# A change to a kernel

A Trainium2 kernel in Tile for eight cores. Each change is traced through the code before it is run; then its result is given, and at the end why.

## The inputs

From the reference program:

~~~python
kernel_name = 'mk_xattn_ffn_d1_seqx_r8_8b2222'
~~~

The reference program's inputs, by name, type and shape, before any split over the cores:

~~~text
x: bfloat16 [8, 128, 128]
ctx_1024: bfloat16 [8, 120, 128]
L0_xattn_Wq: bfloat16 [128, 128]
L0_xattn_bq: bfloat16 [128]
L0_xattn_Wk: bfloat16 [128, 128]
L0_xattn_bk: bfloat16 [128]
L0_xattn_Wv: bfloat16 [128, 128]
L0_xattn_bv: bfloat16 [128]
L0_ffn_gate_w: bfloat16 [8, 128]
L0_ffn_w1: bfloat16 [8, 512, 128]
L0_ffn_w2: bfloat16 [8, 128, 512]
L0_ffn_w3: bfloat16 [8, 512, 128]
~~~

## The kernel

This version passes the check below.

~~~python
import math
import concourse.bass as bass
import concourse.tile as tile
from concourse import mybir
from concourse.libnrt import PhysicalAddress, get_dma_mask_from_physical, logical_to_physical_core_id
BF16 = mybir.dt.bfloat16
F32 = mybir.dt.float32
ALU = mybir.AluOpType
ACT = mybir.ActivationFunctionType
ENG = mybir.EngineType
ALL = ("core_a", "core_b", "hbm")
LOW = ("core_b", "hbm")
GROUP = [list(range(8))]
POOL = [ENG.Pool]
S = 128
SK = 120
D = 128
E = 8
HC = 4
NP = 4
def die_targets(arm):
    base = arm.logical - arm.logical % 8
    die = arm.logical % 8 // 4 * 4
    cores = [logical_to_physical_core_id(base + die + r, arm.node_id_4) for r in range(4)]
    masks = {get_dma_mask_from_physical(int(arm) % 128, c) for c in cores}
    assert len(masks) == 1
    return masks.pop(), cores
def input_shard_spec():
    return {
        "x": (ALL, None, None),
        "ctx_1024": (ALL, None, None),
        "L0_ffn_w1": (None, LOW, None),
        "L0_ffn_w2": (None, None, LOW),
        "L0_ffn_w3": (None, LOW, None),
    }
def kernel(tc: tile.TileContext, ins: dict, outs: list) -> None:
    nc = tc.nc
    out = outs[0]
    x = ins["x"][0]
    ctx = ins["ctx_1024"][0]
    col = lambda ap: ap.rearrange("(p o) -> p o", o=1)
    row = lambda ap: ap.rearrange("(o f) -> o f", o=1)
    scale = 1.0 / math.sqrt(D)
    rows2 = lambda ap: ap.rearrange("j r f -> (j r) f").rearrange("(i q c) f -> q i (c f)", q=128, c=2)
    with tc.sbuf_pool(name="sb", bufs=1) as sb, tc.sbuf_pool(name="wk", bufs=3) as wk, \
            tc.psum_pool(name="ps", bufs=2) as pp, \
            tc.manual_schedule(engines={ENG.DVE, ENG.Activation, ENG.PE, ENG.Pool, ENG.SP}):
        def load(eng, shape, src, name):
            t = sb.tile(shape, BF16, name=name)
            eng.dma_start(out=t[:], in_=src)
            return t
        def ps(shape, dt, name, tag):
            return pp.tile(shape, dt, name=name, tag=tag)
        wq_ = load(nc.sync, [D, D], ins["L0_xattn_Wq"][:, :], "wqw")
        ctxn = load(nc.sync, [SK, D], ctx, "ctxn")
        xn = load(nc.sync, [S, D], x, "xn")
        wk_ = load(nc.sync, [D, D], ins["L0_xattn_Wk"][:, :], "wkw")
        wn = {}
        wsrc = [rows2(ins[f"L0_ffn_w{n}"]) for n in (1, 3, 2)]
        for h in range(2):
            for m in range(3):
                wn[m, h] = load(nc.sync, [128, 2, 2 * D], wsrc[m][:, 2 * h:2 * h + 2, :], f"wn{m}{h}")
        nc.scalar.preload_act_table_set("natural_log_exp_and_others")
        ident = sb.tile([128, 128], BF16, name="ident")
        nc.vector.memset(ident[:], 0.0)
        ones = sb.tile([128, 128], BF16, name="ones")
        nc.vector.memset(ones[:], 1.0)
        eps = sb.tile([128, 1], F32, name="eps")
        nc.vector.memset(eps[:], 1e-5)
        nc.gpsimd.affine_select(out=ident[:], in_=ident[:], compare_op=ALU.not_equal, fill=1.0,
                                base=0, pattern=[[-1, 128]], channel_multiplier=1)
        bk_ = load(nc.gpsimd, [D, 1], col(ins["L0_xattn_bk"][:]), "bk")
        bq_ = load(nc.gpsimd, [D, 1], col(ins["L0_xattn_bq"][:]), "bq")
        wv_ = load(nc.gpsimd, [D, D], ins["L0_xattn_Wv"][:, :], "wvw")
        bv_ = load(nc.gpsimd, [1, D], row(ins["L0_xattn_bv"][:]), "bv")
        gw = load(nc.gpsimd, [E, D], ins["L0_ffn_gate_w"][:, :], "gw")
        cen = sb.tile([128, 128], BF16, name="cen")
        nc.vector.tensor_scalar(cen[:], ident[:], -1.0 / D, None, ALU.add)
        identf = sb.tile([128, 128], F32, name="identf")
        nc.vector.tensor_copy(identf[:], ident[:])
        pwq = ps([D, D], F32, "pwq", "A")
        nc.tensor.matmul(pwq[:], lhsT=cen[:], rhs=wq_[:], start=True, stop=True)
        wqc = sb.tile([D, D], BF16, name="wqc")
        nc.scalar.copy(wqc[:], pwq[:])
        pct = ps([D, SK], BF16, "pct", "B")
        nc.tensor.transpose(pct[:], ctxn[:], ident[:SK, :SK])
        ctxT = sb.tile([D, SK], BF16, name="ctxT")
        nc.vector.tensor_copy(ctxT[:], pct[:])
        pxt = ps([D, S], BF16, "pxt", "A")
        nc.tensor.transpose(pxt[:], xn[:], ident[:])
        xT = sb.tile([D, S], BF16, name="xT")
        nc.vector.tensor_copy(xT[:], pxt[:])
        pk = ps([D, SK], F32, "pk", "B")
        nc.tensor.matmul(pk[:], lhsT=wk_[:], rhs=ctxT[:], start=True, stop=True)
        kT = sb.tile([D, SK], BF16, name="kT")
        nc.scalar.activation(kT[:], pk[:], ACT.Identity, bias=bk_[:])
        pq = ps([D, S], F32, "pq", "A")
        nc.tensor.matmul(pq[:], lhsT=wqc[:], rhs=xT[:], start=True, stop=True)
        st = sb.tile([S, 6], F32, name="st")
        nc.vector.bn_stats(st[:], xn[:])
        mv = sb.tile([S, 2], F32, name="mv")
        nc.vector.bn_aggr(mv[:], st[:])
        bqb = sb.tile([D, S], BF16, name="bqb")
        nc.vector.tensor_scalar(bqb[:], ones[:], bq_[:], None, ALU.mult)
        qT = sb.tile([D, S], BF16, name="qT")
        nc.vector.tensor_copy(qT[:], pq[:])
        lnv = sb.tile([S, 1], F32, name="lnv")
        nc.scalar.activation(lnv[:], mv[:, 1:2], ACT.Ln, bias=eps[:])
        std = sb.tile([S, 1], F32, name="std")
        nc.scalar.activation(std[:], lnv[:], ACT.Exp, scale=0.5)
        rstd = sb.tile([S, 1], F32, name="rstd")
        nc.scalar.activation(rstd[:], lnv[:], ACT.Exp, scale=-0.5)
        pb = ps([S, SK], F32, "pb", "B")
        nc.tensor.matmul(pb[:], lhsT=bqb[:], rhs=kT[:], start=True, stop=True)
        beta = sb.tile([S, SK], F32, name="beta")
        nc.scalar.activation(beta[:], pb[:], ACT.Copy, scale=std[:])
        nrs = sb.tile([S, 1], F32, name="nrs")
        nc.vector.tensor_scalar(nrs[:], rstd[:], -scale, None, ALU.mult)
        psc = ps([S, SK], F32, "psc", "A")
        nc.tensor.matmul(psc[:], lhsT=qT[:], rhs=kT[:], start=True, stop=True)
        s = sb.tile([S, SK], F32, name="s")
        nmax = sb.tile([S, 1], F32, name="nmax")
        nc.vector.tensor_tensor_reduce(out=s[:], in0=psc[:], in1=beta[:], scale=nrs[:], scalar=1e30,
                                       op0=ALU.add, op1=ALU.min, accum_out=nmax[:])
        pexp = sb.tile([S, SK], BF16, name="pexp")
        ssum = sb.tile([S, 1], F32, name="ssum")
        nc.scalar.activation(pexp[:], s[:], ACT.Exp, bias=nmax[:], scale=-1.0, accum_out=ssum[:])
        wtp, mine = [], []
        for i in range(NP):
            wtp.append(ps([128, 3, 2, 128], BF16, f"wt{i}", "CD"[i % 2]))
            mine.append(sb.tile([128, 768], BF16, name=f"mine{i}"))
        def wtrans(i, m):
            src = wn[m, i // 2][:, i % 2, :]
            for c in range(2):
                nc.tensor.transpose(wtp[i][:, m, c, :], src[:, c * D:(c + 1) * D], ident[:])
        def evac13(i):
            nc.scalar.copy(mine[i][:, :512].rearrange("p (m f c) -> p m c f", m=2, c=2), wtp[i][:, 0:2])
        def evac2(i):
            nc.vector.tensor_copy(mine[i][:, 512:], wtp[i][:, 2].rearrange("p c f -> p (c f)"))
        for m in range(2):
            wtrans(0, m)
            wtrans(1, m)
        pv = ps([SK, D], F32, "pv", "B")
        nc.tensor.matmul(pv[:], lhsT=ctxT[:], rhs=wv_[:], start=True, stop=False)
        nc.tensor.matmul(pv[:], lhsT=ones[0:1, :SK], rhs=bv_[:], start=False, stop=True)
        v = sb.tile([SK, D], BF16, name="v")
        nc.scalar.copy(v[:], pv[:])
        wtrans(0, 2)
        wtrans(1, 2)
        evac13(0)
        evac2(0)
        rs = sb.tile([S, 1], F32, name="rs")
        nc.vector.reciprocal(rs[:], ssum[:])
        ppt = ps([SK, S], BF16, "ppt", "A")
        nc.tensor.transpose(ppt[:], pexp[:], ident[:])
        pT = sb.tile([SK, S], BF16, name="pT")
        nc.vector.tensor_copy(pT[:], ppt[:])
        evac13(1)
        evac2(1)
        wtrans(2, 0)
        wtrans(3, 0)
        po = ps([S, D], F32, "po", "B")
        nc.tensor.matmul(po[:], lhsT=pT[:], rhs=v[:], start=True, stop=True)
        for m in range(1, 3):
            wtrans(2, m)
            wtrans(3, m)
        x1 = sb.tile([S, D], F32, name="x1")
        nc.vector.scalar_tensor_tensor(x1[:], po[:], rs[:], xn[:], ALU.mult, ALU.add)
        st2 = sb.tile([S, 6], F32, name="st2")
        nc.vector.bn_stats(st2[:], x1[:])
        mv2 = sb.tile([S, 2], F32, name="mv2")
        nc.vector.bn_aggr(mv2[:], st2[:])
        lnv2 = sb.tile([S, 1], F32, name="lnv2")
        nc.scalar.activation(lnv2[:], mv2[:, 1:2], ACT.Ln, bias=eps[:])
        rstd2 = sb.tile([S, 1], F32, name="rstd2")
        nc.scalar.activation(rstd2[:], lnv2[:], ACT.Exp, scale=-0.5)
        evac13(2)
        evac2(2)
        x2 = sb.tile([S, D], BF16, name="x2")
        nc.vector.tensor_scalar(x2[:], x1[:], mv2[:, 0:1], rstd2[:], ALU.subtract, ALU.mult)
        px2 = ps([D, S], BF16, "px2", "A")
        nc.tensor.transpose(px2[:], x2[:], ident[:])
        evac13(3)
        evac2(3)
        x2T = sb.tile([D, S], BF16, name="x2T")
        nc.vector.tensor_copy(x2T[:], px2[:])
        warm = sb.tile([S, 1], F32, name="warm")
        nc.scalar.activation(warm[:], rstd2[:], ACT.Silu)
        every = [sb.tile([128, HC, 768], BF16, name=f"every{j}") for j in range(NP)]
        with tc.collective(replica_groups=GROUP, shared_outs=[t[:] for t in every], sems=NP) as cc:
            for arm in tc.SwitchCoreId(POOL, n=128):
                slot = arm.logical % 4
                mask, cores = die_targets(arm)
                for j in range(NP):
                    cc.remote_dma_fused([bass.RemoteDMATransfer(
                        dma_engine_mask=mask, srcs=[bass.Src(mine[j][:])],
                        dsts=[bass.Dst(every[j][:, slot, :], rid=PhysicalAddress.from_phys(c).rid,
                                       pnc=PhysicalAddress.from_phys(c).pnc, write_sem=cc.sems[j].sem)
                              for c in cores])])
            for j in range(NP):
                cc.wait_inc(cc.sems[j], 64, acquire=[every[j][:]])
        x2f = sb.tile([S, D], F32, name="x2f")
        nc.vector.tensor_scalar(x2f[:], x1[:], mv2[:, 0:1], rstd2[:], ALU.subtract, ALU.mult)
        px2f = ps([D, S], F32, "px2f", "D")
        nc.tensor.transpose(px2f[:], x2f[:], identf[:])
        x2fT = sb.tile([D, S], F32, name="x2fT")
        nc.vector.tensor_copy(x2fT[:], px2f[:])
        pgw = ps([D, E], BF16, "pgw", "D")
        nc.tensor.transpose(pgw[:], gw[:], ident[:E, :E])
        gwT = sb.tile([D, E], F32, name="gwT")
        nc.scalar.copy(gwT[:], pgw[:])
        pg = ps([S, E], F32, "pg", "D")
        nc.tensor.matmul(pg[:], lhsT=x2fT[:], rhs=gwT[:], start=True, stop=True)
        g = sb.tile([S, E], F32, name="g")
        nc.vector.tensor_copy(g[:], pg[:])
        top = sb.tile([S, 8], F32, name="top")
        nc.vector.max(top[:], g[:])
        df = sb.tile([S, 1], F32, name="df")
        nc.vector.tensor_scalar(df[:], top[:, 0:1], top[:, 1:2], None, ALU.subtract)
        th = sb.tile([S, 1], F32, name="th")
        def up_w(e, hc, m):
            o = (m * 2 + e % 2) * 128
            return every[e // 2][:, hc, o:o + 128]
        def down_w(e, hc):
            w = every[e // 2][:, hc, 512:].rearrange("p (c i q) -> p i q c", c=2, i=2)
            return w[:, e % 2]
        def up(e):
            h1 = ps([128, HC, S], F32, "h1", "A")
            h3 = ps([128, HC, S], F32, "h3", "B")
            for hc in range(HC):
                nc.tensor.matmul(h1[:, hc, :], lhsT=up_w(e, hc, 0), rhs=x2T[:], start=True, stop=True)
            for hc in range(HC):
                nc.tensor.matmul(h3[:, hc, :], lhsT=up_w(e, hc, 1), rhs=x2T[:], start=True, stop=True)
            av = wk.tile([128, HC, S], BF16, name="av")
            nc.scalar.activation(av[:], h1[:], ACT.Silu)
            gt = wk.tile([128, HC, S], BF16, name="gt")
            nc.vector.tensor_mul(gt[:], av[:], h3[:])
            return gt
        def down(e, gt):
            y = ps([S, D], F32, "y", "CD"[e % 2])
            for hc in range(HC):
                nc.tensor.matmul(y[:], lhsT=gt[:, hc, :], rhs=down_w(e, hc),
                                 start=(hc == 0), stop=(hc == HC - 1))
            return y
        acc = [x1]
        def combine(e, y):
            last = e == E - 1
            nxt = sb.tile([S, D], BF16 if last else F32, name=f"acc{e}")
            if e < E - 2:
                yc = wk.tile([S, D], F32, name="yc")
                nc.scalar.activation(yc[:], y[:], ACT.Copy, scale=comb[:, e:e + 1])
                nc.gpsimd.tensor_add(nxt[:], yc[:], acc[0][:])
            else:
                nc.vector.scalar_tensor_tensor(nxt[:], y[:], comb[:, e:e + 1], acc[0][:], ALU.mult, ALU.add)
            acc[0] = nxt
        gt = up(0)
        nc.scalar.activation(th[:], df[:], ACT.Tanh, scale=0.5)
        wlo = sb.tile([S, 1], F32, name="wlo")
        nc.gpsimd.tensor_scalar(wlo[:], th[:], -0.5, 0.5, ALU.mult, ALU.add)
        ca = sb.tile([S, E], F32, name="ca")
        nc.gpsimd.tensor_scalar(ca[:], g[:], top[:, 0:1], th[:], ALU.is_ge, ALU.mult)
        cb = sb.tile([S, E], F32, name="cb")
        nc.gpsimd.tensor_scalar(cb[:], g[:], top[:, 1:2], wlo[:], ALU.is_ge, ALU.mult)
        comb = sb.tile([S, E], F32, name="comb")
        nc.gpsimd.tensor_add(comb[:], ca[:], cb[:])
        for e in range(E):
            nxt = up(e + 1) if e + 1 < E else None
            combine(e, down(e, gt))
            gt = nxt
        allo = sb.tile([64, 8, 2 * D], BF16, name="allo")
        with tc.collective(replica_groups=GROUP, shared_outs=[allo[:]], sems=1, stream="out") as cc:
            inc = cc.remote_dma_broadcast_einops(allo[:], acc[0][:], remote_sem=cc.sems[0],
                                                 repeat="R (p c) f -> S p R (c f)", sizes={"c": 2})
            cc.wait_inc(cc.sems[0], inc, acquire=[allo[:]])
        nc.sync.dma_start(out=out.rearrange("b (p c) d -> p b (c d)", c=2), in_=allo[:])
~~~

## The check

Each version is built for the chip and then run in the instruction-level simulator with its race detector on. The run must end, and the outputs must be finite and agree with the reference within bounds. A version can fail by a data race, a semaphore race, a deadlock, NaN or inf, wrong values, a read of memory that it has not written, or a refusal by the build. The simulator fills memory that was never written with NaN and refuses most reads of bytes that still belong to an earlier tile. Tile gives a tile its slot at its first write; tiles of one tag take their slots in the order in which the code first writes them, while other ready work may be reordered; a deadlock over slots is found when the kernel is built. The race detector takes semaphore waits and drains, with what follows from them, as order. Queue order serves between TensorE's matmuls and transposes, except in the row-tile case below; on another engine it does not order a compute instruction's write after an earlier compute instruction's read, whatever the distance. It also counts as data races, when nothing orders them, two engines on one PSUM bank and 32-partition quadrant, reads included; two matmuls from different row tiles of one tiling mode into one bank and quadrant; and two Pool instructions in which different Q7 cores both read or both write the same 16 partitions, the cores being counted from each operand's start partition. A wait on an engine's compute instruction covers its earlier compute instructions. Most reads of SBUF or PSUM bytes last written under another tensor's name are refused, padding included.

## Change 1, to the kernel above

~~~diff
--- before.py
+++ after.py
@@ -9,7 +9,6 @@
 ACT = mybir.ActivationFunctionType
 ENG = mybir.EngineType
 ALL = ("core_a", "core_b", "hbm")
-LOW = ("core_b", "hbm")
 GROUP = [list(range(8))]
 POOL = [ENG.Pool]
 S = 128
@@ -17,21 +16,17 @@
 D = 128
 E = 8
 HC = 4
-NP = 4
-def die_targets(arm):
-    base = arm.logical - arm.logical % 8
-    die = arm.logical % 8 // 4 * 4
-    cores = [logical_to_physical_core_id(base + die + r, arm.node_id_4) for r in range(4)]
-    masks = {get_dma_mask_from_physical(int(arm) % 128, c) for c in cores}
-    assert len(masks) == 1
-    return masks.pop(), cores
+HP = 2
+def sibling(arm):
+    core = logical_to_physical_core_id(arm.logical ^ 1, arm.node_id_4)
+    return get_dma_mask_from_physical(int(arm) % 128, core), PhysicalAddress.from_phys(core)
 def input_shard_spec():
     return {
         "x": (ALL, None, None),
         "ctx_1024": (ALL, None, None),
-        "L0_ffn_w1": (None, LOW, None),
-        "L0_ffn_w2": (None, None, LOW),
-        "L0_ffn_w3": (None, LOW, None),
+        "L0_ffn_w1": (None, "hbm", None),
+        "L0_ffn_w2": (None, None, "hbm"),
+        "L0_ffn_w3": (None, "hbm", None),
     }
 def kernel(tc: tile.TileContext, ins: dict, outs: list) -> None:
     nc = tc.nc
@@ -41,7 +36,9 @@
     col = lambda ap: ap.rearrange("(p o) -> p o", o=1)
     row = lambda ap: ap.rearrange("(o f) -> o f", o=1)
     scale = 1.0 / math.sqrt(D)
-    rows2 = lambda ap: ap.rearrange("j r f -> (j r) f").rearrange("(i q c) f -> q i (c f)", q=128, c=2)
+    wsrc = [ins["L0_ffn_w1"].rearrange("e (q c) f -> q e (c f)", c=2),
+            ins["L0_ffn_w3"].rearrange("e (q c) f -> q e (c f)", c=2),
+            ins["L0_ffn_w2"].rearrange("e d h -> d e h")]
     with tc.sbuf_pool(name="sb", bufs=1) as sb, tc.sbuf_pool(name="wk", bufs=3) as wk, \
             tc.psum_pool(name="ps", bufs=2) as pp, \
             tc.manual_schedule(engines={ENG.DVE, ENG.Activation, ENG.PE, ENG.Pool, ENG.SP}):
@@ -56,8 +53,7 @@
         xn = load(nc.sync, [S, D], x, "xn")
         wk_ = load(nc.sync, [D, D], ins["L0_xattn_Wk"][:, :], "wkw")
         wn = {}
-        wsrc = [rows2(ins[f"L0_ffn_w{n}"]) for n in (1, 3, 2)]
-        for h in range(2):
+        for h in range(4):
             for m in range(3):
                 wn[m, h] = load(nc.sync, [128, 2, 2 * D], wsrc[m][:, 2 * h:2 * h + 2, :], f"wn{m}{h}")
         nc.scalar.preload_act_table_set("natural_log_exp_and_others")
@@ -86,20 +82,20 @@
         nc.tensor.transpose(pct[:], ctxn[:], ident[:SK, :SK])
         ctxT = sb.tile([D, SK], BF16, name="ctxT")
         nc.vector.tensor_copy(ctxT[:], pct[:])
+        st = sb.tile([S, 6], F32, name="st")
+        nc.vector.bn_stats(st[:], xn[:])
         pxt = ps([D, S], BF16, "pxt", "A")
         nc.tensor.transpose(pxt[:], xn[:], ident[:])
         xT = sb.tile([D, S], BF16, name="xT")
         nc.vector.tensor_copy(xT[:], pxt[:])
+        mv = sb.tile([S, 2], F32, name="mv")
+        nc.vector.bn_aggr(mv[:], st[:])
         pk = ps([D, SK], F32, "pk", "B")
         nc.tensor.matmul(pk[:], lhsT=wk_[:], rhs=ctxT[:], start=True, stop=True)
         kT = sb.tile([D, SK], BF16, name="kT")
         nc.scalar.activation(kT[:], pk[:], ACT.Identity, bias=bk_[:])
         pq = ps([D, S], F32, "pq", "A")
         nc.tensor.matmul(pq[:], lhsT=wqc[:], rhs=xT[:], start=True, stop=True)
-        st = sb.tile([S, 6], F32, name="st")
-        nc.vector.bn_stats(st[:], xn[:])
-        mv = sb.tile([S, 2], F32, name="mv")
-        nc.vector.bn_aggr(mv[:], st[:])
         bqb = sb.tile([D, S], BF16, name="bqb")
         nc.vector.tensor_scalar(bqb[:], ones[:], bq_[:], None, ALU.mult)
         qT = sb.tile([D, S], BF16, name="qT")
@@ -125,45 +121,54 @@
         pexp = sb.tile([S, SK], BF16, name="pexp")
         ssum = sb.tile([S, 1], F32, name="ssum")
         nc.scalar.activation(pexp[:], s[:], ACT.Exp, bias=nmax[:], scale=-1.0, accum_out=ssum[:])
-        wtp, mine = [], []
-        for i in range(NP):
-            wtp.append(ps([128, 3, 2, 128], BF16, f"wt{i}", "CD"[i % 2]))
-            mine.append(sb.tile([128, 768], BF16, name=f"mine{i}"))
-        def wtrans(i, m):
-            src = wn[m, i // 2][:, i % 2, :]
-            for c in range(2):
-                nc.tensor.transpose(wtp[i][:, m, c, :], src[:, c * D:(c + 1) * D], ident[:])
-        def evac13(i):
-            nc.scalar.copy(mine[i][:, :512].rearrange("p (m f c) -> p m c f", m=2, c=2), wtp[i][:, 0:2])
-        def evac2(i):
-            nc.vector.tensor_copy(mine[i][:, 512:], wtp[i][:, 2].rearrange("p c f -> p (c f)"))
-        for m in range(2):
-            wtrans(0, m)
-            wtrans(1, m)
+        mine, every, wtp = [], [], []
+        for e in range(E):
+            mine.append(sb.tile([128, 6, 128], BF16, name=f"mine{e}"))
+            every.append(sb.tile([128, 6, 128], BF16, name=f"every{e}"))
+        def wtrans(e, ms=(0, 1, 2)):
+            if len(wtp) == e:
+                wtp.append(ps([128, 6, 128], BF16, f"wt{e}", "C"))
+            for m in ms:
+                src = wn[m, e // 2][:, e % 2, :]
+                src = src.rearrange("d (q c) -> c d q", c=2) if m == 2 else src.rearrange("q (c f) -> c q f", c=2)
+                for c in range(2):
+                    nc.tensor.transpose(wtp[e][:, 2 * m + c, :], src[c], ident[:])
+        def evac(e, eng):
+            (nc.scalar.copy if eng == "act" else nc.vector.tensor_copy)(mine[e][:], wtp[e][:])
+        def exchange(lo, hi, stream):
+            with tc.collective(replica_groups=GROUP, shared_outs=[t[:] for t in every[lo:hi]], sems=hi - lo,
+                               stream=stream) as cc:
+                for arm in tc.SwitchCoreId(POOL, n=128):
+                    mask, to = sibling(arm)
+                    for e in range(lo, hi):
+                        cc.remote_dma_fused([bass.RemoteDMATransfer(
+                            dma_engine_mask=mask, srcs=[bass.Src(mine[e][:])],
+                            dsts=[bass.Dst(every[e][:], rid=to.rid, pnc=to.pnc, write_sem=cc.sems[e - lo].sem)])])
+                for e in range(lo, hi):
+                    cc.wait_inc(cc.sems[e - lo], 16, acquire=[every[e][:]])
+        wtrans(0)
         pv = ps([SK, D], F32, "pv", "B")
         nc.tensor.matmul(pv[:], lhsT=ctxT[:], rhs=wv_[:], start=True, stop=False)
         nc.tensor.matmul(pv[:], lhsT=ones[0:1, :SK], rhs=bv_[:], start=False, stop=True)
         v = sb.tile([SK, D], BF16, name="v")
         nc.scalar.copy(v[:], pv[:])
-        wtrans(0, 2)
-        wtrans(1, 2)
-        evac13(0)
-        evac2(0)
+        wtrans(1)
+        evac(0, "dve")
+        evac(1, "act")
         rs = sb.tile([S, 1], F32, name="rs")
         nc.vector.reciprocal(rs[:], ssum[:])
         ppt = ps([SK, S], BF16, "ppt", "A")
         nc.tensor.transpose(ppt[:], pexp[:], ident[:])
         pT = sb.tile([SK, S], BF16, name="pT")
         nc.vector.tensor_copy(pT[:], ppt[:])
-        evac13(1)
-        evac2(1)
-        wtrans(2, 0)
-        wtrans(3, 0)
+        wtrans(2, (0, 1))
         po = ps([S, D], F32, "po", "B")
         nc.tensor.matmul(po[:], lhsT=pT[:], rhs=v[:], start=True, stop=True)
-        for m in range(1, 3):
-            wtrans(2, m)
-            wtrans(3, m)
+        wtrans(2, (2,))
+        evac(2, "act")
+        pgw = ps([D, E], BF16, "pgw", "D")
+        nc.tensor.transpose(pgw[:], gw[:], ident[:E, :E])
+        wtrans(3)
         x1 = sb.tile([S, D], F32, name="x1")
         nc.vector.scalar_tensor_tensor(x1[:], po[:], rs[:], xn[:], ALU.mult, ALU.add)
         st2 = sb.tile([S, 6], F32, name="st2")
@@ -174,72 +179,47 @@
         nc.scalar.activation(lnv2[:], mv2[:, 1:2], ACT.Ln, bias=eps[:])
         rstd2 = sb.tile([S, 1], F32, name="rstd2")
         nc.scalar.activation(rstd2[:], lnv2[:], ACT.Exp, scale=-0.5)
-        evac13(2)
-        evac2(2)
+        gwT = sb.tile([D, E], F32, name="gwT")
+        nc.scalar.copy(gwT[:], pgw[:])
+        x1c = sb.tile([S, D], F32, name="x1c")
+        nc.vector.tensor_scalar(x1c[:], x1[:], mv2[:, 0:1], None, ALU.subtract)
+        wtrans(4)
+        px1c = ps([D, S], F32, "px1c", "D")
+        nc.tensor.transpose(px1c[:], x1c[:], identf[:])
         x2 = sb.tile([S, D], BF16, name="x2")
-        nc.vector.tensor_scalar(x2[:], x1[:], mv2[:, 0:1], rstd2[:], ALU.subtract, ALU.mult)
+        nc.vector.tensor_scalar(x2[:], x1c[:], rstd2[:], None, ALU.mult)
         px2 = ps([D, S], BF16, "px2", "A")
         nc.tensor.transpose(px2[:], x2[:], ident[:])
-        evac13(3)
-        evac2(3)
+        evac(3, "dve")
         x2T = sb.tile([D, S], BF16, name="x2T")
         nc.vector.tensor_copy(x2T[:], px2[:])
         warm = sb.tile([S, 1], F32, name="warm")
         nc.scalar.activation(warm[:], rstd2[:], ACT.Silu)
-        every = [sb.tile([128, HC, 768], BF16, name=f"every{j}") for j in range(NP)]
-        with tc.collective(replica_groups=GROUP, shared_outs=[t[:] for t in every], sems=NP) as cc:
-            for arm in tc.SwitchCoreId(POOL, n=128):
-                slot = arm.logical % 4
-                mask, cores = die_targets(arm)
-                for j in range(NP):
-                    cc.remote_dma_fused([bass.RemoteDMATransfer(
-                        dma_engine_mask=mask, srcs=[bass.Src(mine[j][:])],
-                        dsts=[bass.Dst(every[j][:, slot, :], rid=PhysicalAddress.from_phys(c).rid,
-                                       pnc=PhysicalAddress.from_phys(c).pnc, write_sem=cc.sems[j].sem)
-                              for c in cores])])
-            for j in range(NP):
-                cc.wait_inc(cc.sems[j], 64, acquire=[every[j][:]])
-        x2f = sb.tile([S, D], F32, name="x2f")
-        nc.vector.tensor_scalar(x2f[:], x1[:], mv2[:, 0:1], rstd2[:], ALU.subtract, ALU.mult)
-        px2f = ps([D, S], F32, "px2f", "D")
-        nc.tensor.transpose(px2f[:], x2f[:], identf[:])
-        x2fT = sb.tile([D, S], F32, name="x2fT")
-        nc.vector.tensor_copy(x2fT[:], px2f[:])
-        pgw = ps([D, E], BF16, "pgw", "D")
-        nc.tensor.transpose(pgw[:], gw[:], ident[:E, :E])
-        gwT = sb.tile([D, E], F32, name="gwT")
-        nc.scalar.copy(gwT[:], pgw[:])
-        pg = ps([S, E], F32, "pg", "D")
-        nc.tensor.matmul(pg[:], lhsT=x2fT[:], rhs=gwT[:], start=True, stop=True)
-        g = sb.tile([S, E], F32, name="g")
-        nc.vector.tensor_copy(g[:], pg[:])
-        top = sb.tile([S, 8], F32, name="top")
-        nc.vector.max(top[:], g[:])
-        df = sb.tile([S, 1], F32, name="df")
-        nc.vector.tensor_scalar(df[:], top[:, 0:1], top[:, 1:2], None, ALU.subtract)
-        th = sb.tile([S, 1], F32, name="th")
-        def up_w(e, hc, m):
-            o = (m * 2 + e % 2) * 128
-            return every[e // 2][:, hc, o:o + 128]
-        def down_w(e, hc):
-            w = every[e // 2][:, hc, 512:].rearrange("p (c i q) -> p i q c", c=2, i=2)
-            return w[:, e % 2]
+        wtrans(5)
+        x1cT = sb.tile([D, S], F32, name="x1cT")
+        nc.vector.tensor_copy(x1cT[:], px1c[:])
+        evac(4, "dve")
+        evac(5, "dve")
+        hrs = sb.tile([S, 1], F32, name="hrs")
+        nc.gpsimd.tensor_scalar(hrs[:], rstd2[:], 0.5, None, ALU.mult)
+        def wsl(e, hc, m):
+            return (mine[e] if hc < HP else every[e])[:, 2 * m + hc % HP, :]
         def up(e):
             h1 = ps([128, HC, S], F32, "h1", "A")
             h3 = ps([128, HC, S], F32, "h3", "B")
             for hc in range(HC):
-                nc.tensor.matmul(h1[:, hc, :], lhsT=up_w(e, hc, 0), rhs=x2T[:], start=True, stop=True)
+                nc.tensor.matmul(h1[:, hc, :], lhsT=wsl(e, hc, 0), rhs=x2T[:], start=True, stop=True)
             for hc in range(HC):
-                nc.tensor.matmul(h3[:, hc, :], lhsT=up_w(e, hc, 1), rhs=x2T[:], start=True, stop=True)
+                nc.tensor.matmul(h3[:, hc, :], lhsT=wsl(e, hc, 1), rhs=x2T[:], start=True, stop=True)
             av = wk.tile([128, HC, S], BF16, name="av")
             nc.scalar.activation(av[:], h1[:], ACT.Silu)
             gt = wk.tile([128, HC, S], BF16, name="gt")
             nc.vector.tensor_mul(gt[:], av[:], h3[:])
             return gt
         def down(e, gt):
-            y = ps([S, D], F32, "y", "CD"[e % 2])
+            y = ps([S, D], F32, "y", "C")
             for hc in range(HC):
-                nc.tensor.matmul(y[:], lhsT=gt[:, hc, :], rhs=down_w(e, hc),
+                nc.tensor.matmul(y[:], lhsT=gt[:, hc, :], rhs=wsl(e, hc, 2),
                                  start=(hc == 0), stop=(hc == HC - 1))
             return y
         acc = [x1]
@@ -253,8 +233,24 @@
             else:
                 nc.vector.scalar_tensor_tensor(nxt[:], y[:], comb[:, e:e + 1], acc[0][:], ALU.mult, ALU.add)
             acc[0] = nxt
+        exchange(0, 6, "early")
         gt = up(0)
-        nc.scalar.activation(th[:], df[:], ACT.Tanh, scale=0.5)
+        wtrans(6)
+        pg = ps([S, E], F32, "pg", "D")
+        nc.tensor.matmul(pg[:], lhsT=x1cT[:], rhs=gwT[:], start=True, stop=True)
+        g = sb.tile([S, E], F32, name="g")
+        nc.vector.tensor_copy(g[:], pg[:])
+        top = sb.tile([S, 8], F32, name="top")
+        nc.vector.max(top[:], g[:])
+        df = sb.tile([S, 1], F32, name="df")
+        nc.vector.tensor_scalar(df[:], top[:, 0:1], top[:, 1:2], None, ALU.subtract)
+        th = sb.tile([S, 1], F32, name="th")
+        nc.scalar.activation(th[:], df[:], ACT.Tanh, scale=hrs[:])
+        evac(6, "act")
+        nxt = up(1)
+        wtrans(7)
+        evac(7, "dve")
+        exchange(6, E, "late")
         wlo = sb.tile([S, 1], F32, name="wlo")
         nc.gpsimd.tensor_scalar(wlo[:], th[:], -0.5, 0.5, ALU.mult, ALU.add)
         ca = sb.tile([S, E], F32, name="ca")
@@ -264,9 +260,8 @@
         comb = sb.tile([S, E], F32, name="comb")
         nc.gpsimd.tensor_add(comb[:], ca[:], cb[:])
         for e in range(E):
-            nxt = up(e + 1) if e + 1 < E else None
             combine(e, down(e, gt))
-            gt = nxt
+            gt, nxt = nxt, (up(e + 2) if e + 2 < E else None)
         allo = sb.tile([64, 8, 2 * D], BF16, name="allo")
         with tc.collective(replica_groups=GROUP, shared_outs=[allo[:]], sems=1, stream="out") as cc:
             inc = cc.remote_dma_broadcast_einops(allo[:], acc[0][:], remote_sem=cc.sems[0],
~~~

### Trace

1. The diff, in order.
- `LOW`, `NP` and `die_targets` go; `HP = 2` and `sibling(arm)` come, the target being `arm.logical ^ 1`.
- Shard specs of w1, w3 and w2 narrow to `"hbm"`; `wsrc` has new rearranges; the load loop runs `h` over 4.
- `bn_stats` and `bn_aggr` on `xn` move earlier.
- Eight `mine{e}` and eight `every{e}` tiles [128, 6, 128] replace four wider pairs; `wt{e}` are PSUM tiles, all on tag C.
- `exchange` makes one transfer per expert and waits for 16, in streams "early" (six sems) and "late" (two).
- Gate: `x1c`, `px1c`, `x1cT`, `hrs`; `pgw`, `px1c`, `pg` on tag D; Tanh takes `scale=hrs[:]`.
- `wsl` replaces `up_w` and `down_w`; `y` uses tag C only; the expert loop runs two `up` calls ahead.

2. Do the load shapes fit? In the passing code, w1's 8 experts give 4 groups of 256 rows, so a four-way shard is [8, 128, 128] with hidden size 512. Two-way gives [8, 256, 128]. `"e (q c) f -> q e (c f)"` with c=2 yields [128, 8, 256]. w2 is sharded on its last dim, [8, 128, 256], and `"e d h -> d e h"` gives [128, 8, 256]. Slices `2*h:2*h+2`, h=0..3, fill [128, 2, 256] and end at expert 8. All bytes are written.

3. Do the hidden indices agree between up and down weights? For m=0 or 1, partition q, half c is hidden row 2q+c; transposing `src[c]` = [q, f] puts [f, q] in block 2m+c. For m=2, `"d (q c) -> c d q"` takes column 2q+c and gives [q, d] in block 4+c. Both label block c, position q as hidden 2q+c. `wsl(e, hc, m)` reads block `2*m + hc % HP`: hc=0,1 from `mine`, hc=2,3 from `every`, the same core's half in both products. The sum over hidden does not care which half is first, so odd cores agree within rounding.

4. Does `logical ^ 1` hold the other half? The passing code keeps a (core_b, hbm) group inside four consecutive logical ids, and `ALL` lists hbm last. With the last axis minor, hbm is bit 0 and the sibling has the complement. The mesh definition is not printed; the lines shown agree with this reading.

5. Semaphore counts. Formerly four senders each raised `cc.sems[j]` by 16, and the wait was 64. Now one sender writes `every[e]` and sem e-lo: early e=0..5 use sems 0..5, late e=6,7 use sems 0,1 of another collective. Each wait is 16, the full count of one transfer. The Trainium skill's DMA page says only the full 16 means all data landed; no two transfers share a semaphore, so the early completions of one cannot fill another's count. The old assertion showed one mask for every core of a die, the sibling included. Each `every[e]` tile has one remote writer and is in `shared_outs`; the three streams have distinct names.

6. Source bytes: `mine[0..5]` are evacuated by lines placed ahead of `exchange(0, 6, "early")`, and `mine[6..7]` ahead of the late one. They are written once, so the remote read meets only TensorE reads.

7. PSUM space and slots. Four tags of two bufs make eight banks; `wt` is 6·128·2 = 1536 bytes, one bank. On tag C: wt0, wt1 free; wt2 follows `evac(0)` (DVE), wt3 `evac(1)` (ACT), wt4 `evac(2)` (ACT), wt5 `evac(3)` (DVE), wt6 and wt7 `evac(4)` and `evac(5)`, y0 `evac(6)`, y1 `evac(7)`, y2 the combine of y0. Tag D: `pgw`, `px1c`, then `pg` after the `gwT` copy. The split `wtrans(2, (0, 1))`, `wtrans(2, (2,))` appends only once, since the second call finds length 3.

8. Can the engine orders form a cycle? PE: wt2 blocks before `po`, needing `evac(0)`, which stands on DVE ahead of `pT` and needs only wt0. `wtrans(4)` needs `evac(2)`, on ACT before `lnv2`, fed by wt2. `wtrans(5)` stands after px2 on PE and needs `evac(3)`, which follows `x2` on DVE; `x2` needs `rstd2`, which needs `po`. `px1c` and `px2` precede `wtrans(5)`, so `x2T` and `x1cT` proceed. No edge returns.

9. The remote part: PE's `up(0)` waits for the early exchange on Pool, which needs `hrs` and evacs 0 to 5, all fed by PE work before `up(0)`. The late exchange needs evacs 6 and 7: `wtrans(6)` follows `up(0)`, `wtrans(7)` follows `up(1)`, both before `down(0)`. ACT runs Silu(0), Tanh, `evac(6)`, Silu(1); Tanh's `df` comes from `pg`, before `up(1)` on PE. Pool's `wlo` to `comb` stand behind the late wait, but that wait needs nothing from a combine. Closed.

10. Expert loop: e=0 uses gt0, then builds gt2; e=3 uses gt3 and builds gt5; e=5 builds gt7; e=6 and 7 build none. `gt` has three bufs and two live. `up(6)` reads `every[6]`, after the late acquire.

11. Gate values: logits of `x1c` lack the positive factor rstd2, so top-two order and `is_ge` masks stand. Tanh of df·0.5·rstd2 equals the old Tanh of half the scaled difference. `x2` = x1c·rstd2 is the old value.

12. Legality: `hrs` is Pool on SBUF; `identf` and `px1c` are F32 alike. bf16 transposes write even, word-aligned runs, where the skill's PSUM page says each element lands at its address. Each `evac` is one engine reading a bank after the transposes. The moved `bn_stats` reads loaded `xn`; the semaphores Tile places serve `bn_aggr`.

13. Forecast: no fault found. The riskiest new access is TensorE's read of `every[e]` by `wsl`; it is closed by `cc.wait_inc(cc.sems[e - lo], 16, acquire=[every[e][:]])` with one 16-count sender. The residual doubt is the unprinted axis order and the collective's own handshake. A pass is expected.

Verdict before the run: it passes the check (chance of passing: 82 in 100).

### Result

The version passed the check.

## Why change 1 passed

A near version read memory that it had not written, or went out of bounds:

~~~text
concourse.bass_interp.WorkerFailure: Worker process crashed during simulation: 1 (exit code 1), 2 (exit code 1), 3 (exit code 1), 4 (exit code 1), 5 (exit code 1), 6 (exit code 1), 7 (exit code 1), 8 (exit code 1)
Worker 1 raised RuntimeError: Attempt to read data for sbuf tensor every0_208 (id: 50) accessed memory that's uninitialized
(The other workers' errors are in this exception's `raised`, and on stderr.)
~~~

From that version to this one:

~~~diff
--- before.py
+++ after.py
@@ -136,4 +136,15 @@
         def evac(e, eng):
             (nc.scalar.copy if eng == "act" else nc.vector.tensor_copy)(mine[e][:], wtp[e][:])
+        def exchange(lo, hi, stream):
+            with tc.collective(replica_groups=GROUP, shared_outs=[t[:] for t in every[lo:hi]], sems=hi - lo,
+                               stream=stream) as cc:
+                for arm in tc.SwitchCoreId(POOL, n=128):
+                    mask, to = sibling(arm)
+                    for e in range(lo, hi):
+                        cc.remote_dma_fused([bass.RemoteDMATransfer(
+                            dma_engine_mask=mask, srcs=[bass.Src(mine[e][:])],
+                            dsts=[bass.Dst(every[e][:], rid=to.rid, pnc=to.pnc, write_sem=cc.sems[e - lo].sem)])])
+                for e in range(lo, hi):
+                    cc.wait_inc(cc.sems[e - lo], 16, acquire=[every[e][:]])
         wtrans(0)
         pv = ps([SK, D], F32, "pv", "B")
@@ -223,4 +234,5 @@
                 nc.vector.scalar_tensor_tensor(nxt[:], y[:], comb[:, e:e + 1], acc[0][:], ALU.mult, ALU.add)
             acc[0] = nxt
+        exchange(0, 6, "early")
         gt = up(0)
         wtrans(6)
@@ -239,13 +251,5 @@
         wtrans(7)
         evac(7, "dve")
-        with tc.collective(replica_groups=GROUP, shared_outs=[t[:] for t in every], sems=E) as cc:
-            for arm in tc.SwitchCoreId(POOL, n=128):
-                mask, to = sibling(arm)
-                for e in range(E):
-                    cc.remote_dma_fused([bass.RemoteDMATransfer(
-                        dma_engine_mask=mask, srcs=[bass.Src(mine[e][:])],
-                        dsts=[bass.Dst(every[e][:], rid=to.rid, pnc=to.pnc, write_sem=cc.sems[e].sem)])])
-            for e in range(E):
-                cc.wait_inc(cc.sems[e], 16, acquire=[every[e][:]])
+        exchange(6, E, "late")
         wlo = sb.tile([S, 1], F32, name="wlo")
         nc.gpsimd.tensor_scalar(wlo[:], th[:], -0.5, 0.5, ALU.mult, ALU.add)
~~~

The easiest place to break is TensorE's first read of a received tile. In `up(0)`, `wsl` takes `every[0]` for hc=2 and 3, and only the sibling's DMA fills that tile.

The deciding rule is a settled fact about the tools: by default `cc.wait_inc` executes nothing and holds no engine. It declares a coming count, and of this core's accesses (reads and writes) of the `acquire=` buffers only those that come later in the code wait for it. The line must therefore precede the first reader in the code.

Here `exchange(0, 6, "early")` stands directly before `gt = up(0)`, so reads of `every[0]` to `every[5]` wait for 16 on their semaphores. `exchange(6, E, "late")` stands after `evac(7, "dve")` and before the expert loop, whose e=4 and e=5 trips call `up(6)` and `up(7)`. Each `mine[e]` is evacuated before the exchange that sends it.

The near version had one collective for all eight tiles, at the place of the late one. `up(0)` and `up(1)` were written before it, so their reads of `every[0]` and `every[1]` carried no wait. The message names `every0_208` as uninitialized. It names no instruction; the reader is likely the first hc=2 matmul of `up(0)`. Splitting the collective and moving six tiles ahead prevents this.

On a chip. No chip run of this version is shown, and a pass in the simulator leaves that open.

The trace in hindsight. The forecast was right. Steps 9 and 10 decided it, placing the early exchange before `up(0)` and `up(6)` after the late acquire; step 13 named the right read and its acquire.

Step 9 is false in "Pool's `wlo` to `comb` stand behind the late wait": `cc.wait_inc` holds no engine by default, so on Pool they follow only the late sends.

Step 4 guessed the mesh axis order, which is not printed. The pass settles that `logical ^ 1` supplied the other half in this check, and that the handshake doubted in step 13 caused no failure there.

To carry over. When a collective is split or moved relative to its consumers, find the first read of each received tile in code order and check that the `cc.wait_inc` acquiring that tile is written before it; a later declaration protects no earlier read.
